# A change to a kernel

A Trainium2 kernel in Tile for eight cores. Each change is traced through the code before it is run; then its result is given, and at the end why.

## The inputs

From the reference program:

~~~python
kernel_name = 'mk_adj_resnorm_d1_adj_1024_871dae'
_drawn_inputs = setup_float32
def setup_float32(seed: int = 0):
    np.random.seed(seed)
    _w = jnp.asarray
    def _rec_inputs():
        import jax
        import jax.numpy as jnp
        _gk = jax.random.key(0)
        x = -0.0002928 + 1 * jax.random.normal(jax.random.fold_in(_gk, 1), (4096, 1024), jnp.float32)
        _a = jax.random.bernoulli(jax.random.fold_in(_gk, 2), 0.00195312, (4096, 4096))
        _af = _a.astype(jnp.float32)
        adj = _af
        return x, adj
    x, adj = _rec_inputs()
    def _L0_gnn_setup():
        import jax, jax.numpy as jnp
        import numpy as np
        N = 4096
        D_IN = 1024
        H = 16
        DH = D_IN // H
        ALPHA = 0.2
        MASK_VAL = -65500.0
        key = jax.random.key(0)
        ks = jax.random.split(key, 7)
        x = jax.random.normal(ks[0], (N, D_IN), dtype=jnp.float32)
        adj = jax.random.randint(ks[1], (N, N), 0, 2).astype(jnp.float32)
        s = 1.0 / np.sqrt(D_IN)
        W_seq = jax.random.normal(ks[2], (D_IN, D_IN), dtype=jnp.float32) * s
        a1 = jax.random.normal(ks[3], (DH,), dtype=jnp.float32) / np.sqrt(DH)
        a2 = jax.random.normal(ks[4], (DH,), dtype=jnp.float32) / np.sqrt(DH)
        W_out = jax.random.normal(ks[5], (D_IN, D_IN), dtype=jnp.float32) * s
        b_out = jax.random.normal(ks[6], (D_IN,), dtype=jnp.float32) * 0.01
        return {'x': x, 'adj': adj, 'W_seq': W_seq, 'a1': a1, 'a2': a2, 'W_out': W_out, 'b_out': b_out}
    _L0_gnn_all = _L0_gnn_setup()
    _L0_gnn_in = {k: v for k, v in _L0_gnn_all.items() if k in ('W_seq', 'a1', 'a2', 'W_out', 'b_out', )}
    del _L0_gnn_all
    return {
        "x": x,
        "adj": adj,
        "L0_gnn_W_seq": _L0_gnn_in["W_seq"],
        "L0_gnn_a1": _L0_gnn_in["a1"],
        "L0_gnn_a2": _L0_gnn_in["a2"],
        "L0_gnn_W_out": _L0_gnn_in["W_out"],
        "L0_gnn_b_out": _L0_gnn_in["b_out"],
    }
def setup_float32(seed=0):
    import zlib
    import numpy as np
    out = dict(_drawn_inputs(seed))
    spreads = {}
    factors = {'L0_gnn_b_out': 6.668}
    for name, (base, spread) in spreads.items():
        noise = np.random.default_rng([zlib.crc32(name.encode()), seed]).standard_normal(out[name].shape)
        drawn = base * np.exp(spread * noise) if base else spread * noise
        out[name] = jnp.asarray(drawn.astype(out[name].dtype))
    for name, factor in factors.items():
        out[name] = (out[name] * factor).astype(out[name].dtype)
    return out
def setup_inputs():
    return {k: jnp.asarray(v).astype(jnp.bfloat16) for k, v in setup_float32(0).items()}
~~~

## The kernel

This version passes the check below. Parts that the changes do not touch are left out, as marked.

~~~python
from collections import deque
import concourse.bass as bass
from concourse import mybir
from concourse.masks import make_identity
from concourse.replica_groups import get_cc_xor_peer_info
ALU = mybir.AluOpType
ACTF = mybir.ActivationFunctionType
AX = mybir.AxisListType
BF = mybir.dt.bfloat16
F32 = mybir.dt.float32
F16 = mybir.dt.float16
U32 = mybir.dt.uint32
U16 = mybir.dt.uint16
N, D, H, DH = 4096, 1024, 16, 64
RT = 4
ET = 9
K = 32
F = D + 2 * H
ALPHA = 0.2
MASK = 65500.0
ZS = 2
ZR = 8 * ZS
ZF = D + H + 16
SPREAD = 40.0
GROUPS = [list(range(8))]
def input_shard_spec():
    r = ("core_a", "core_b", "hbm")
    return {"x": (r, None), "adj": (r, None)}
def _rank0_route(arm):
    rank = arm.logical % 8
    peer = get_cc_xor_peer_info(arm.logical, rank, node_id_4=arm.node_id_4)
    route = dict(pid=peer.peer_pid, routing_id=peer.peer_routing_id, dma_engine_mask=peer.peer_dma_mask)
    return rank, route
def _arrivals_at_rank0():
    return [bin(get_cc_xor_peer_info(r, r, node_id_4=0).peer_dma_mask).count("1") for r in range(1, 8)]
def kernel(tc, ins, outs):
    nc = tc.nc
    x, adj = ins["x"], ins["adj"]
    w_seq, w_out = ins["L0_gnn_W_seq"], ins["L0_gnn_W_out"]
    a1, a2, b_out = ins["L0_gnn_a1"], ins["L0_gnn_a2"], ins["L0_gnn_b_out"]
    out = outs[0]
    table = nc.dram_tensor("seq_table", [8, 512, F], U16)
    table_rows = table[:, :, :].flatten().rearrange("(a b) -> a b", b=F)
    lands = [nc.dram_tensor(f"land{t}", [8, 128, D], BF) for t in range(RT)]
    zpart = nc.dram_tensor("zero_partials", [8, ZR, ZF], BF)
    s2h = nc.dram_tensor("score2_by_head", [H, N], F32)
    s1d = nc.dram_tensor("score1_by_tile", [RT, 128, H], F32)
    fin = nc.dram_tensor("dense_rows", [RT, 128, D], BF)
    landf = nc.dram_tensor("dense_all", [8, RT, 128, D], BF)
    rank = nc.sync.partition_id()
    on0 = rank == 0
    ET_ = mybir.EngineType
# ... lines 53 to 59 left out
    ):
        nc.scalar.preload_act_table_set("natural_log_exp_and_others")
        xt = [cp.tile([128, D], BF, name=f"x{t}") for t in range(RT)]
        wseq = wp.tile([128, 8, D], BF, name="wseq", tag="b16", bufs=2)
        WT = wp.tile([128, 8, 8, 128], BF, name="WT", tag="b16", bufs=2)
        ad = [wp.tile([128, N], BF, name=f"ad{t}", tag="b8", bufs=10) for t in range(RT)]
        wv = w_seq[:, :].rearrange("(k p) n -> p k n", p=128)
        def load_x(t):
            nc.sync.dma_start(out=xt[t][:], in_=x[t * 128:(t + 1) * 128, :])
        def load_adj(t):
            nc.sync.dma_start(out=ad[t][:], in_=adj[t * 128:(t + 1) * 128, :])
        acol = cp.tile([128, 2], BF, name="acol")
# ... lines 72 to 83 left out
        bo = cp.tile([2, D], BF, name="bo")
        nc.vector.memset(bo[:], 1.0)
        nc.scalar.dma_start(out=bo[0:1, :], in_=b_out[:].unsqueeze(0))
        ident = cp.tile([128, 128], BF, name="ident")
        make_identity(nc, ident[:])
        ablk = cp.tile([128, 2, 2], BF, name="ablk")
        nc.vector.memset(ablk[:], 0.0)
        seg_iota = cp.tile([128, 256], BF, name="seg_iota")
        nc.gpsimd.iota(seg_iota[:], [[1, 256]], base=1, channel_multiplier=0, allow_small_or_imprecise_dtypes=True)
        seg_base = cp.tile([128, 16, 8], BF, name="seg_base")
        nc.gpsimd.iota(seg_base[:], [[256, 16], [0, 8]], base=0, channel_multiplier=0, allow_small_or_imprecise_dtypes=True)
        upper = cp.tile([128, 128], BF, name="upper")
        nc.gpsimd.memset(upper[:], 1.0)
        nc.gpsimd.affine_select(out=upper[:], in_=upper[:], compare_op=ALU.is_gt, fill=0.0, base=0, pattern=[[1, 128]], channel_multiplier=-1)
        iota_e = cp.tile([128, ET * 128], F16, name="iota_e")
        nc.gpsimd.iota(iota_e[:], [[1, ET * 128]], base=0, channel_multiplier=0, allow_small_or_imprecise_dtypes=True)
        iota_k = cp.tile([128, K], F32, name="iota_k")
        nc.gpsimd.iota(iota_k[:], [[1, K]], base=0, channel_multiplier=0, allow_small_or_imprecise_dtypes=True)
        epos = cp.tile([128, ET], F32, name="epos")
        nc.gpsimd.iota(epos[:], [[128, ET]], base=0, channel_multiplier=1, allow_small_or_imprecise_dtypes=True)
        ones_r = cp.tile([2, 128], BF, name="ones_r")
        nc.vector.memset(ones_r[:], 1.0)
        ones32 = cp.tile([32, 128], F32, name="ones32")
        nc.vector.memset(ones32[:], 1.0)
        identf = cp.tile([128, 128], F32, name="identf")
        nc.vector.tensor_copy(identf[:], ident[:])
        ones_f = cp.tile([128, 128], F32, name="ones_f")
        nc.gpsimd.memset(ones_f[:], 1.0)
        ones_b = cp.tile([128, 128], BF, name="ones_b")
        nc.gpsimd.memset(ones_b[:], 1.0)
        minus = cp.tile([128, ZR], BF, name="minus")
        nc.gpsimd.memset(minus[:], -1.0)
        degs = cp.tile([128, RT], F32, name="degs")
        esum = cp.tile([128, 2], F32, name="esum")
        zfb = cp.tile([128, RT + 1], BF, name="zfb")
        nc.gpsimd.memset(zfb[:], 0.0)
        zone = cp.tile([128, RT, ZS], F32, name="zone")
        zbad = cp.tile([128, 1], F32, name="zbad")
        s1zone = cp.tile([128, ZS * H], F32, name="s1zone")
        s1zall = cp.tile([128, 8, ZS * H], F32, name="s1zall")
        V = cp.tile([128, RT, K + 1 + H], F32, name="V")
        mine = cp.tile([128, RT, F], U16, name="mine")
        s2v = mine[:, :, D:F].bitcast(F32)
        s2own = cp.tile([128, RT, H], F32, name="s2own")
        s2all = cp.tile([128, 8, RT, H], F32, name="s2all")
        wa = cp.tile([128, 8, 2, 8, 2], BF, name="wa")
        wout = wp.tile([128, 8, D], BF, name="wout", tag="b16", bufs=2)
        xT = [None] * RT
        def x_transpose(t):
            pt = ps.tile([128, 8, 128], BF, name="sm")
            for k in range(8):
                nc.tensor.transpose(pt[:, k, :], xt[t][:, k * 128:(k + 1) * 128], ident[:])
            xT[t] = wp.tile([128, 8, 128], BF, name=f"xT{t}")
            nc.scalar.copy(xT[t][:], pt[:])
        def fold_scores(fill):
            pwa = ps.tile([128, 8, 8, 2, 2], F32, name="sm")
            for g in range(4):
                pt = pb.tile([128, 2, 8, 128], BF, name="mm")
# ... lines 142 to 153 left out
        def fold_mm(pwa, g):
            for k in (2 * g, 2 * g + 1):
                for c in range(8):
                    nc.tensor.matmul(pwa[:, k, c, :, :].rearrange("p a b -> p (a b)"), WT[:, k, c, :], ablk[:].rearrange("p a b -> p (a b)"), start=True, stop=True)
        def project_seq(t):
            sq = pb.tile([128, D], F32, name="mm")
            for k in range(8):
                for hf in range(2):
                    nc.tensor.matmul(sq[:, hf * 512:(hf + 1) * 512], xT[t][:, k, :], wseq[:, k, hf * 512:(hf + 1) * 512], start=(k == 0), stop=(k == 7))
            dst = mine[:, t, 0:D].bitcast(BF)
            nc.scalar.copy(dst.rearrange("p (d h) -> p h d", h=H), sq[:].rearrange("p (h d) -> p h d", h=H))
        def project_scores(t):
            sp = ps.tile([128, 2, H], F32, name="sm")
            for k in range(8):
                nc.tensor.matmul(sp[:].rearrange("p a b -> p (a b)"), xT[t][:, k, :], wa[:, k, :, :, :].rearrange("p q c b -> p (q c b)"), start=(k == 0), stop=(k == 7))
            nc.scalar.copy(s2v[:, t, :], sp[:, 1, :])
            nc.scalar.copy(s2own[:, t, :], sp[:, 1, :])
            nc.scalar.copy(V[:, t, K + 1:], sp[:, 0, :])
        st = [dict() for _ in range(RT)]
        s1e = [cp.tile([128, ET, H], F32, name=f"s1e{t}") for t in range(RT)]
        jidx = [cp.tile([128, ET], U32, name=f"ji{t}") for t in range(RT)]
        onehot = [cp.tile([128, ET, 128], BF, name=f"oh{t}") for t in range(RT)]
        def encode(t, eng, lo=0, hi=16):
            e3 = ad[t][:].rearrange("p (s c) -> p s c", s=16)[:, lo:hi, :]
            eng.tensor_tensor(e3, e3, seg_iota[:].unsqueeze(1).to_broadcast([128, hi - lo, 256]), ALU.mult)
        def segment(t, s):
            if s == 0:
                st[t]["sl"] = wp.tile([128, 16, 8], BF, name="sl", bufs=RT)
            nc.vector.max(st[t]["sl"][:, s, :], ad[t][:, s * 256:(s + 1) * 256])
        def slots(t):
            sl = st[t]["sl"]
            mk = wp.tile([128, 16, 8], BF, name="mk", bufs=2)
            slg = wp.tile([128, 16, 8], F32, name="slg", bufs=2)
            deg = degs[:, t:t + 1]
            degb = wp.tile([128, 1], BF, name="degb", bufs=4)
            half = wp.tile([128, 1], F32, name="half", bufs=4)
            nc.vector.tensor_scalar(mk[:], sl[:], 0.0, None, ALU.is_gt)
            yield 1
            nc.vector.tensor_reduce(deg, mk[:].rearrange("p a b -> p (a b)"), AX.X, ALU.add)
            nc.vector.tensor_tensor(mk[:], mk[:], seg_base[:], ALU.mult)
            nc.vector.tensor_copy(degb[:], deg)
            nc.vector.tensor_tensor(slg[:], sl[:], mk[:], ALU.add)
            nc.vector.tensor_scalar(half[:], deg, 0.5, -0.5, ALU.mult, ALU.add)
            st[t].update(degb=degb, half=half)
            yield 1
            cur = slg[:].rearrange("p a b -> p (a b)")
            for r in range(K // 8):
                nc.vector.max(V[:, t, 8 * r:8 * r + 8], cur)
                yield 1
                if r < K // 8 - 1:
                    nx = wp.tile([128, 128], F32, name="nx", bufs=4)
                    nc.vector.match_replace(nx[:], V[:, t, 8 * r:8 * r + 8], cur, 0.0)
                    cur = nx[:]
                    yield 1
        def ranges(t):
            half = st[t]["half"]
            po = ps.tile([128, 512], F32, name="sm")
            nc.tensor.matmul(po[:, 0:1], upper[:], st[t]["degb"][:], start=True, stop=True)
            yield 1
            nmid = wp.tile([128, 1], F32, name="nmid", bufs=4)
            nc.vector.scalar_tensor_tensor(nmid[:], po[:, 0:1], -1.0, half[:], ALU.mult, ALU.subtract)
            nc.vector.tensor_copy(V[:, t, K:K + 1], po[:, 0:1])
            dist = wp.tile([128, ET * 128], F16, name="dist", bufs=2)
            nc.scalar.activation(dist[:], iota_e[:], ACTF.Abs, bias=nmid[:])
            vh = wp.tile([128, 2, K + 1 + H], BF, name="vh", bufs=2)
            yield 1
            nc.vector.tensor_copy(vh[:, 0, :], V[:, t, :])
            yield 1
            nc.vector.tensor_tensor(vh[:, 1, :], V[:, t, :], vh[:, 0, :], ALU.subtract)
            yield 3
            OT = wp.tile([128, ET, 128], BF, name="OT", bufs=2)
            nc.vector.tensor_scalar(OT[:].rearrange("p a b -> p (a b)"), dist[:], half[:], None, ALU.is_le)
            st[t].update(OT=OT, vh=vh)
        def spread(t):
            OT, vh = st[t]["OT"], st[t]["vh"]
            ev = ps.tile([128, ET, K + 1 + H], F32, name="sm")
            for e in range(ET):
                for q in range(2):
                    nc.tensor.matmul(ev[:, e, :], OT[:, e, :], vh[:, q, :], start=(q == 0), stop=(q == 1))
            pt = pb.tile([128, 2048], BF, name="mm")
            for e in range(ET):
                nc.tensor.transpose(pt[:, e * 128:(e + 1) * 128], OT[:, e, :], ident[:])
            nc.scalar.copy(s1e[t][:], ev[:, :, K + 1:])
            nc.scalar.copy(onehot[t][:].rearrange("p a b -> p (a b)"), pt[:, 0:ET * 128])
            st[t]["ev"] = ev
            yield 5
        def pick(t):
            ev = st[t]["ev"]
            ke = wp.tile([128, ET], F32, name="ke", bufs=2)
            nc.vector.tensor_tensor(ke[:], epos[:], ev[:, :, K], ALU.subtract)
            yield 1
            sel = wp.tile([128, ET, K], F32, name="sel", bufs=2)
            nc.vector.tensor_tensor(sel[:], iota_k[:].unsqueeze(1).to_broadcast([128, ET, K]), ke[:].unsqueeze(2).to_broadcast([128, ET, K]), ALU.is_equal)
            yield 1
            nc.vector.tensor_tensor(sel[:], sel[:], ev[:, :, 0:K], ALU.mult)
            yield 1
            jf = wp.tile([128, ET], F32, name="jf", bufs=2)
            nc.vector.tensor_reduce(jf[:], sel[:], AX.X, ALU.add)
            yield 1
            nc.vector.tensor_scalar(jidx[t][:], jf[:], 1.0, 0.0, ALU.subtract, ALU.max)
        mbc = cp.tile([128, 2 * H], F32, name="mbc")
        def score_range():
            mm2 = wp.tile([128, 2, H], F32, name="mm2")
            s2r = s2all[:].rearrange("p r t h -> p h (r t)")
            nc.vector.tensor_reduce(mm2[:, 1, :], s2r, AX.X, ALU.min)
            nc.vector.tensor_reduce(mm2[:, 0, :], s2r, AX.X, ALU.max)
            nc.vector.tensor_scalar(mm2[:, 1, :], mm2[:, 1, :], -1.0, None, ALU.mult)
            pm = ps.tile([32, 128], F32, name="sm")
            nc.tensor.transpose(pm[:], mm2[:].rearrange("p a b -> p (a b)"), identf[:])
            yield 3
            mx = wp.tile([32, 1], F32, name="mx")
            nc.vector.tensor_reduce(mx[:], pm[:], AX.X, ALU.max)
            yield 1
            dg = wp.tile([32, 32], F32, name="dg")
            nc.vector.tensor_scalar(dg[:], identf[0:32, 0:32], mx[:], None, ALU.mult)
            pm2 = ps.tile([128, 32], F32, name="sm")
            nc.tensor.matmul(pm2[:], ones32[:], dg[:], start=True, stop=True)
            yield 3
            nc.vector.tensor_copy(mbc[:], pm2[:])
        zb = wp.tile([128, 8 * D], BF, name="zb", tag="b16", bufs=2)
        zoff = [0]
        def carve(parts, n, dt=BF):
            m = n * (2 if dt == F32 else 1)
            a = zb[0:parts, zoff[0]:zoff[0] + m]
            zoff[0] += m
            return a.bitcast(F32) if dt == F32 else a
        def by_head(ap):
            return ap.rearrange("p (s h) -> p s h", h=H)
        zsb, zr = carve(ZR, ZF), carve(ZR, ZF)
        zoneT = carve(ZR, RT * 128).rearrange("p (t i) -> p t i", t=RT)
        zwide = carve(128, RT * ZR).rearrange("p (t s r) -> p t s r", t=RT, s=ZS)
        W = carve(128, RT * ZR * H).rearrange("p (t f) -> p t f", t=RT)
        def enc_sums():
            for hf in range(2):
                c = slice(2048 * (1 - hf), 2048 * (2 - hf))
                nc.scalar.activation(zb[:, 0:2048], ad[3][:, c], ACTF.Copy, accum_out=esum[:, hf:hf + 1])
        def zero_rows():
            zr1 = wp.tile([128, RT, ZS, H], F32, name="zr1")
            zr2 = wp.tile([128, ZS * H], F32, name="zr2")
            nc.vector.tensor_scalar(zfb[:, 0:3], degs[:, 0:3], 0.0, None, ALU.is_equal)
            nc.vector.tensor_tensor(esum[:, 0:1], esum[:, 0:1], esum[:, 1:2], ALU.add)
            yield 1
            nc.vector.tensor_scalar(zfb[:, 3:4], esum[:, 0:1], 0.0, None, ALU.is_equal)
            pz = pb.tile([128, 512], F32, name="mm")
            nc.tensor.matmul(pz[:, 0:RT + 1], upper[:], zfb[:], start=True, stop=False)
            for k in range(1, RT + 1):
                nc.tensor.matmul(pz[:, k:RT + 1], ones_b[:], zfb[:, 0:RT + 1 - k], start=False, stop=(k == RT))
            yield 3
            for s in range(ZS):
                nc.vector.scalar_tensor_tensor(zone[:, :, s], pz[:, 0:RT], float(s), zfb[:, 0:RT], ALU.is_equal, ALU.mult)
            nc.vector.tensor_scalar(zbad[:], pz[:, RT:RT + 1], float(ZS), None, ALU.is_gt)
            yield 1
            for s in range(ZS):
                nc.vector.tensor_tensor(zr1[:, :, s, :], V[:, :, K + 1:], zone[:, :, s:s + 1].to_broadcast([128, RT, H]), ALU.mult)
            yield 1
            nc.vector.tensor_reduce(zr2[:], zr1[:].rearrange("p t s h -> p (s h) t"), AX.X, ALU.add)
            pz = pb.tile([128, 512], F32, name="mm")
            nc.tensor.matmul(pz[:, 0:ZS * H], ones_f[:], zr2[:], start=True, stop=True)
            yield 3
            nc.vector.tensor_copy(s1zone[:], pz[:, 0:ZS * H])
        def check_edges(t):
            if t == 0:
                st[0]["chk"] = pb.tile([ZR, 512], F32, name="mm")
            for c in range(8):
                nc.tensor.matmul(st[0]["chk"][:], ones_b[:, 0:ZR], ad[t][:, c * 512:(c + 1) * 512], start=(t == 0 and c == 0), stop=False)
        def check_listed(t):
            nc.tensor.matmul(st[0]["chk"][:, 0:128], minus[:], st[t]["sl"][:].rearrange("p a b -> p (a b)"), start=False, stop=False)
        def check_counts():
            over = wp.tile([128, 3, RT], F32, name="over")
            ovb = wp.tile([128, RT], BF, name="ovb")
            nc.vector.tensor_tensor(over[:, 0, :], degs[:], V[:, :, K], ALU.add)
            nc.vector.tensor_scalar(over[:, 1, :], degs[:], float(K), zbad[:], ALU.is_gt, ALU.add)
            yield 1
            nc.vector.tensor_scalar(over[:, 0, :], over[:, 0, :], float(ET * 128), None, ALU.is_gt)
            yield 1
            nc.vector.tensor_tensor(ovb[:], over[:, 0, :], over[:, 1, :], ALU.add)
            chk = st[0]["chk"]
            nc.tensor.matmul(chk[:, 0:RT], ones_b[:, 0:ZR], ovb[:], start=False, stop=True)
            missed = carve(ZR, 1, F32)
            junk = carve(ZR, 512)
            nc.scalar.activation(junk, chk[:], ACTF.Copy, accum_out=missed)
            rng = carve(ZR, H, F32)
            nc.vector.tensor_tensor(rng, mbc[0:ZR, 0:H], mbc[0:ZR, H:2 * H], ALU.add)
            yield 1
            wide = carve(ZR, 1, F32)
            nc.vector.tensor_reduce(wide, rng, AX.X, ALU.max)
            yield 1
            nc.vector.tensor_scalar(wide, wide, SPREAD, None, ALU.is_gt)
            st[0]["flags"] = (wide, missed)
        def zero_partials():
            zm = carve(128, ZR * H, F32)
            nc.vector.tensor_tensor(by_head(zm), by_head(s1zall[:].rearrange("p r f -> p (r f)")), mbc[:, 0:H].unsqueeze(1).to_broadcast([128, ZR, H]), ALU.add)
            am = carve(128, RT * H, F32)
            nc.vector.tensor_tensor(by_head(am), s2own[:], mbc[:, 0:H].unsqueeze(1).to_broadcast([128, RT, H]), ALU.subtract)
            A, C = carve(128, RT * H), carve(128, RT * H)
            nc.scalar.activation(A, am, ACTF.Exp)
            nc.scalar.activation(C, am, ACTF.Exp, scale=ALPHA)
            ba, ea = carve(128, ZR * H, F32), carve(128, ZR * H, F32)
            nc.vector.tensor_scalar(ba, zm, 1.0 - ALPHA, 0.0, ALU.mult, ALU.min)
            nc.vector.tensor_scalar(ea, zm, ALPHA - 1.0, 0.0, ALU.mult, ALU.min)
            B, E = carve(128, ZR * H), carve(128, ZR * H)
            nc.scalar.activation(B, ba, ACTF.Exp)
            nc.scalar.activation(E, ea, ACTF.Exp)
            yield 2
            ce = carve(128, RT * ZR * H)
            def outer(o, a, b):
                nc.vector.tensor_tensor(o.rearrange("p t (s h) -> p t s h", h=H), by_head(b).unsqueeze(1).to_broadcast([128, RT, ZR, H]), by_head(a).unsqueeze(2).to_broadcast([128, RT, ZR, H]), ALU.mult)
            ce = ce.rearrange("p (t f) -> p t f", t=RT)
            outer(W, A, B)
            yield 1
            outer(ce, C, E)
            yield 1
            nc.vector.tensor_tensor(W, W, ce, ALU.max)
        def zero_sums():
            pn = pb.tile([ZR, H, DH], F32, name="mm")
            for h in range(H):
                for t in range(RT):
                    nc.tensor.matmul(pn[:, h, :], by_head(W[:, t, :])[:, :, h], mine[:, t, 0:D].bitcast(BF).rearrange("p (d h) -> p d h", h=H)[:, :, h], start=(t == 0), stop=(t == RT - 1))
            pd = ps.tile([ZR, ZR, H], F32, name="sm")
            for t in range(RT):
                nc.tensor.matmul(pd[:].rearrange("p s h -> p (s h)"), ones_b[:, 0:ZR], W[:, t, :], start=(t == 0), stop=(t == RT - 1))
            nc.scalar.copy(zsb[:, 0:D].rearrange("p (d h) -> p h d", h=H), pn[:])
            yield 2
            wide, missed = st[0]["flags"]
            nc.vector.tensor_tensor(zsb[:, D + H:D + H + 1], wide, missed, ALU.add)
            dz = carve(ZR, ZR * H, F32)
            nc.vector.tensor_tensor(by_head(dz), pd[:], identf[0:ZR, 0:ZR].unsqueeze(2).to_broadcast([ZR, ZR, H]), ALU.mult)
            yield 1
            with nc.allow_low_precision("denominator partials are summed in float32 and rounded once"):
                nc.vector.tensor_reduce(zsb[:, D:D + H], dz.rearrange("p (s h) -> p h s", h=H), AX.X, ALU.add)
        def zero_map():
            nc.vector.tensor_copy(zwide, zone[:].unsqueeze(3).to_broadcast([128, RT, ZS, 8]))
            pt = ps.tile([ZR, RT, 128], BF, name="sm")
            for t in range(RT):
                nc.tensor.transpose(pt[:, t, :], zwide[:, t, :, :].rearrange("p s r -> p (s r)"), ident[:])
            nc.scalar.copy(zoneT, pt[:])
        CH = 3
        def gathers(t):
            gs = []
            for c in range(ET // CH):
                G = wp.tile([128, CH, F], U16, name="G", tag="b8", bufs=10)
                for q in range(CH):
                    e = CH * c + q
                    nc.gpsimd.indirect_dma_start(G[:, q, :], None, table_rows, bass.IndirectOffsetOnAxis(ap=jidx[t][:, e:e + 1], axis=0), bounds_check=N - 1, oob_is_err=False)
                gs.append(G)
            st[t]["gs"] = gs
        def weigh(t, parts=1):
            u = wp.tile([128, ET, H], F32, name="u", bufs=2)
            lm = wp.tile([128, ET, H], F32, name="lm", bufs=2)
            w = wp.tile([128, ET, H], BF, name="w", bufs=3)
            st[t]["w"] = w
            nc.vector.tensor_tensor(lm[:], s1e[t][:], mbc[:, 0:H].unsqueeze(1).to_broadcast([128, ET, H]), ALU.add)
            nc.vector.scalar_tensor_tensor(lm[:], lm[:], ALPHA, lm[:], ALU.mult, ALU.max)
            for p in range(parts):
                for c in range(p * 3 // parts, (p + 1) * 3 // parts):
                    cs = slice(CH * c, CH * c + CH)
                    nc.vector.tensor_tensor(u[:, cs, :], st[t]["gs"][c][:, :, D:F].bitcast(F32), s1e[t][:, cs, :], ALU.add)
                ps_ = slice(p * ET // parts, (p + 1) * ET // parts)
                yield 1
                nc.vector.scalar_tensor_tensor(u[:, ps_, :], u[:, ps_, :], ALPHA, u[:, ps_, :], ALU.mult, ALU.max)
                yield 1
                nc.vector.tensor_tensor(u[:, ps_, :], u[:, ps_, :], lm[:, ps_, :], ALU.subtract)
                nc.scalar.activation(w[:, ps_, :], u[:, ps_, :], ACTF.Exp)
                yield 2
        on_pool = [(2, 7), (2, 8), (3, 6), (3, 7), (3, 8)]
        def pool_scale(t):
            for u, e in on_pool:
                if u == t:
                    gv = st[t]["gs"][e // CH][:, e % CH, 0:D].bitcast(BF).rearrange("p (d h) -> p d h", h=H)
                    nc.gpsimd.tensor_tensor(gv, gv, st[t]["w"][:, e, :].unsqueeze(1).to_broadcast([128, DH, H]), ALU.mult)
        def attend(t, e):
            if e == 0:
                st[t]["acc"] = pb.tile([128, D], F32, name="mm")
                st[t]["den"] = ps.tile([128, H], F32, name="sm")
            acc, den, w, G = st[t]["acc"], st[t]["den"], st[t]["w"], st[t]["gs"][e // CH]
            q = e % CH
            gv = G[:, q, 0:D].bitcast(BF).rearrange("p (d h) -> p d h", h=H)
            if (t, e) not in on_pool:
                nc.vector.tensor_tensor(gv, gv, w[:, e, :].unsqueeze(1).to_broadcast([128, DH, H]), ALU.mult)
            for hf in range(2):
                nc.tensor.matmul(acc[:, hf * 512:(hf + 1) * 512], onehot[t][:, e, :], G[:, q, hf * 512:(hf + 1) * 512].bitcast(BF), start=(e == 0), stop=False)
            nc.tensor.matmul(den[:], onehot[t][:, e, :], w[:, e, :], start=(e == 0), stop=False)
        def add_zero_rows(t):
            acc, den = st[t]["acc"], st[t]["den"]
            for hf in range(2):
                nc.tensor.matmul(acc[:, hf * 512:(hf + 1) * 512], zoneT[:, t, :], zr[:, hf * 512:(hf + 1) * 512], start=False, stop=True)
            nc.tensor.matmul(den[:], zoneT[:, t, :], zr[:, D:D + H], start=False, stop=True)
        def normalize(t):
            add_zero_rows(t)
            rd = wp.tile([128, H], F32, name="rd", bufs=2)
            nc.vector.tensor_scalar(rd[:], st[t]["den"][:], 1e-30, None, ALU.max)
            nc.vector.reciprocal(rd[:], rd[:])
            hid = wp.tile([128, D], BF, name="hid", bufs=2)
            nc.vector.tensor_tensor(hid[:].rearrange("p (h d) -> p d h", h=H), st[t]["acc"][:].rearrange("p (d h) -> p d h", h=H), rd[:].unsqueeze(1).to_broadcast([128, DH, H]), ALU.mult)
            st[t]["hid"] = hid
            hidden_T(t)
        def hidden_T(t):
            hid = st[t]["hid"]
            pt = ps.tile([128, 8, 128], BF, name="sm")
            for k in range(8):
                nc.tensor.transpose(pt[:, k, :], hid[:, k * 128:(k + 1) * 128], ident[:])
            hT = wp.tile([128, 8, 128], BF, name="hT", bufs=2)
            nc.scalar.copy(hT[:], pt[:])
            st[t]["hT"] = hT
        def outproj(t, parts, between=lambda: None, wout=wout):
            hT = st[t]["hT"]
            neg = wp.tile([128, D], F32, name="neg")
            ex = wp.tile([128, D], BF, name="ex", bufs=2)
            n = D // parts
            pos = []
            for p in range(parts):
                po = pb.tile([128, n], F32, name="mm")
                pos.append(po)
                for k in range(8):
                    for q in range(0, n, 512):
                        nc.tensor.matmul(po[:, q:q + 512], hT[:, k, :], wout[:, k, p * n + q:p * n + q + 512], start=(k == 0), stop=False)
                for q in range(0, n, 512):
                    nc.tensor.matmul(po[:, q:q + 512], ones_r[:], bo[:, p * n + q:p * n + q + 512], start=False, stop=True)
                sl = slice(p * n, (p + 1) * n)
                nc.scalar.activation(neg[:, sl], po[:], ACTF.Relu, scale=-1.0, bias=1.0)
                between()
                nc.scalar.activation(ex[:, sl], neg[:, sl], ACTF.Exp, scale=-1.0)
            st[t].update(po=pos, ex=ex)
        def residual(t, parts=1):
            po, ex = st[t]["po"], st[t]["ex"]
            y = wp.tile([128, D], BF, name="y", bufs=2)
            sm = wp.tile([128, 6], F32, name="sm6", bufs=2)
            for p in range(parts):
                sl = slice(p * D // parts, (p + 1) * D // parts)
                nc.vector.tensor_tensor(y[:, sl], po[p][:], ex[:, sl], ALU.max)
                nc.vector.scalar_tensor_tensor(y[:, sl], y[:, sl], 1.0, xt[t][:, sl], ALU.mult, ALU.add, accum_out=sm[:, 4 + p:5 + p])
            if parts == 2:
                nc.vector.tensor_tensor(sm[:, 4:5], sm[:, 4:5], sm[:, 5:6], ALU.add)
            nc.vector.tensor_scalar(sm[:, 1:2], sm[:, 4:5], -1.0 / D, None, ALU.mult)
            nc.scalar.activation(ex[:], y[:], ACTF.Square, bias=sm[:, 1:2], accum_out=sm[:, 2:3])
            st[t].update(y=y, sm=sm)
        def variance(t):
            sm = st[t]["sm"]
            nc.vector.tensor_scalar(sm[:, 2:3], sm[:, 2:3], 1.0 / D, 1e-5, ALU.mult, ALU.add)
            nc.scalar.activation(sm[:, 2:3], sm[:, 2:3], ACTF.Ln)
            nc.scalar.activation(sm[:, 3:4], sm[:, 2:3], ACTF.Exp, scale=-0.5)
        def scale(t):
            y, sm = st[t]["y"], st[t]["sm"]
            o = wp.tile([128, D], BF, name="o", bufs=3)
            nc.vector.tensor_scalar(o[:], y[:], sm[:, 1:2], sm[:, 3:4], ALU.add, ALU.mult)
            st[t]["o"] = o
        def dense(buf, hid, xf):
            wo = buf[:].rearrange("p (k n) -> p k n", k=8)
            nc.sync.dma_start(out=wo, in_=w_out[:, :].rearrange("(k p) n -> p k n", p=128))
            st[RT:] = [dict(hid=hid)]
            xt[RT:] = [xf]
            hidden_T(RT)
            outproj(RT, 1, wout=wo)
            residual(RT)
            variance(RT)
            scale(RT)
        with tc.collective(replica_groups=GROUPS, shared_outs=[table[:, :, :], s2all[:], s1zall[:]], sems=RT + 2) as cc:
            def send(t):
                return cc.remote_dma_broadcast_einops(table[:, t * 128:(t + 1) * 128, :], mine[:, t, :], remote_sem=cc.sems[t], repeat="R p f -> S R p f")
            fillers = deque()
            def fill(n):
                for _ in range(n):
                    if fillers:
                        fillers.popleft()()
            def run(*stages):
                for stage in stages:
                    for n in stage:
                        fill(n)
            def merge(*stages):
                live = list(stages)
                while live:
                    for stage in list(live):
                        n = next(stage, None)
                        if n is None:
                            live.remove(stage)
                        else:
                            yield n - 1
            def queue_tile(t, enc):
                if enc:
                    for lo in range(8 if t == 3 else 0, 16, 4):
                        fillers.append(lambda lo=lo: encode(t, nc.vector, lo, lo + 4))
                for q in range(16):
                    fillers.append(lambda q=q: segment(t, q))
            def project(t):
                project_seq(t)
                project_scores(t)
# ... lines 540 to 554 left out
            send(1)
            check_edges(0)
            project(2)
            send(2)
            project(3)
            inc2 = cc.remote_dma_broadcast_einops(s2all[:].rearrange("p r t h -> p r (t h)"), s2own[:].rearrange("p t h -> p (t h)"), remote_sem=cc.sems[RT], repeat="R p f -> S p R f")
            send(3)
            fill(99)
            queue_tile(2, True)
            run(slots(1))
            fill(99)
            queue_tile(3, True)
            run(slots(2))
            check_edges(1)
            check_edges(2)
            enc_sums()
            run(merge(ranges(0), ranges(1), zero_rows()), spread(0), merge(pick(0), spread(1)))
            inc3 = cc.remote_dma_broadcast_einops(s1zall[:], s1zone[:], remote_sem=cc.sems[RT + 1], repeat="R p f -> S p R f")
            zero_map()
            cc.wait_inc(cc.sems[RT], inc2, acquire=[s2all[:]])
            fill(99)
            rng = score_range()
            fillers.extend([lambda: next(rng, None)] * 4)
            run(merge(pick(1), slots(3)))
            fill(99)
            for t in range(RT):
                cc.wait_inc(cc.sems[t], inc, acquire=[table[:, t * 128:(t + 1) * 128, :]])
            cc.wait_inc(cc.sems[RT + 1], inc3, acquire=[s1zall[:]])
        arrivals = _arrivals_at_rank0()
        out_v = out[:, :].rearrange("(r t p) f -> t r p f", t=RT, p=128)
        gathers(0)
        gathers(1)
        nc.gpsimd.dma_start(out=wout[:], in_=w_out[:, :].rearrange("(k p) n -> p k n", p=128))
        with tc.collective(replica_groups=GROUPS, shared_outs=[l[:, :, :] for l in lands] + [zpart[:, :, :]], sems=RT + 7) as cc:
            def ship(t):
                o = st[t]["o"]
                for arm in tc.SwitchCoreId([mybir.EngineType.Pool], n=128):
                    rank, route = _rank0_route(arm)
                    if rank:
                        cc.remote_dma(lands[t][rank, :, :], o[:], remote_sem=cc.sems[t + rank - 1 if t == RT - 1 else t], **route)
                    elif t == 0:
                        cc.wait_entry_barrier(synchronizes=[lands[t][:, :, :]])
                nc.sync.dma_start(out=out_v[t][0], in_=o[:], cond=on0, cond_hint=True)
            def store(t):
                if t < RT - 1:
                    for arm in tc.SwitchCoreId([mybir.EngineType.Pool], n=128):
                        if arm.logical % 8 == 0:
                            cc.wait_inc(cc.sems[t], sum(arrivals), acquire=[lands[t][:, :, :]])
                    nc.sync.dma_start(out=out_v[t][1:8], in_=lands[t][1:8, :, :], cond=on0, cond_hint=True)
                else:
                    for r in range(1, 8):
                        for arm in tc.SwitchCoreId([mybir.EngineType.Pool], n=128):
                            if arm.logical % 8 == 0:
                                cc.wait_inc(cc.sems[t + r - 1], arrivals[r - 1], acquire=[lands[t][r, :, :]])
                        nc.sync.dma_start(out=out_v[t][r], in_=lands[t][r, :, :], cond=on0, cond_hint=True)
            attends = deque(lambda e=e: attend(0, e) for e in range(ET))
            first = weigh(0, 3)
            fillers.extend(([lambda: next(first, None)] * 3 + [lambda: attends.popleft()()] * 3) * 3)
            run(merge(ranges(2), ranges(3)))
            check_edges(3)
            for t in range(RT):
                check_listed(t)
            run(merge(spread(2), check_counts()), pick(2), zero_partials(), spread(3), pick(3))
            fill(99)
            gathers(2)
            run(merge(zero_sums(), weigh(1)))
            incz = cc.remote_dma_broadcast_einops(zpart[:, :, :], zsb, remote_sem=cc.sems[RT + 6], repeat="R p f -> S R p f")
            gathers(3)
            cc.wait_inc(cc.sems[RT + 6], incz, acquire=[zpart[:, :, :]])
            for s in range(ZS):
                nc.sync.dma_start(out=zr[s * 8:(s + 1) * 8, :], in_=zpart[:, bass.ds(rank * ZS + s, 1), :].squeeze(1))
            for e in range(7):
                attend(1, e)
            normalize(0)
            for e in range(7, ET):
                attend(1, e)
            run(weigh(2))
            pool_scale(2)
            outproj(0, 1)
            for t in range(1, RT + 1):
                def edges(lo, hi):
                    if t + 1 < RT:
                        for e in range(lo, hi):
                            attend(t + 1, e)
                edges(0, 1)
                if t > 1:
                    variance(t - 2)
                edges(1, 2)
                if t == RT - 1:
                    outproj(t - 1, 1, lambda: normalize(t))
                elif t < RT:
                    normalize(t)
                edges(2, 3)
                if t > 1:
                    scale(t - 2)
                    ship(t - 2)
                edges(3, 6)
                if t + 2 < RT:
                    run(weigh(t + 2))
                    pool_scale(t + 2)
                edges(6, 9)
                if t > 1:
                    store(t - 2)
                residual(t - 1, 2 if t == RT else 1)
                if t < RT and t != RT - 2:
                    outproj(t, 2 if t == RT - 1 else 1)
            variance(RT - 1)
            scale(RT - 1)
            ship(RT - 1)
            store(RT - 1)
        pf = pb.tile([1, 512], F32, name="mm")
        nc.tensor.matmul(pf[:, 0:1], zr[:, D + H:D + H + 1], ones_b[0:ZR, 0:1], start=True, stop=True)
        flag = cp.tile([1, 1], U32, name="flag")
        nc.vector.tensor_scalar(flag[:], pf[0:1, 0:1], 0.0, None, ALU.is_gt)
        rv = nc.values_load(flag[0:1, 0:1], min_val=0, max_val=1)
        with tc.If(rv > 0):
            bufA = wp.tile([128, 8 * D], BF, name="bufA", tag="b16", bufs=2)
            bufB = wp.tile([128, 8 * D], BF, name="bufB", tag="b16", bufs=2)
            rows = [wp.tile([128, RT, D], BF, name=f"rows{r}", tag="b8", bufs=10) for r in range(8)]
            am1 = wp.tile([128, N], BF, name="am1", tag="b8", bufs=10)
            prob = wp.tile([128, N], BF, name="prob", tag="b8", bufs=10)
# ... lines 676 to 679 left out
            for c in range(4):
                pt = pb.tile([H, 8, 128], F32, name="mm")
# ... lines 682 to 686 left out
            s1c = wp.tile([128, H], F32, name="s1c")
            stat = wp.tile([128, 3], F32, name="stat")
            hidf = wp.tile([128, D], BF, name="hid", bufs=2)
            xf = wp.tile([128, D], BF, name="ex", bufs=2)
            with tc.For_i(0, RT, 1) as i:
# ... lines 692 to 695 left out
                for h in range(H):
# ... lines 697 to 704 left out
                    acc = pb.tile([128, 512], F32, name="mm")
                    for c in range(4):
                        pt = ps.tile([128, 8, 128], BF, name="sm")
# ... lines 708 to 710 left out
                        pT = wp.tile([128, 8, 128], BF, name="hT", bufs=2)
# ... lines 712 to 720 left out
            with tc.collective(replica_groups=GROUPS, shared_outs=[landf[:, :, :, :]], sems=1) as cc:
                for t in range(RT):
                    inc = cc.remote_dma_broadcast_einops(landf[:, t, :, :], done[:, t, :], remote_sem=cc.sems[0], repeat="R p f -> S R p f")
                cc.wait_inc(cc.sems[0], RT * inc, acquire=[landf[:, :, :, :]])
            for t in range(RT):
                nc.sync.dma_start(out=out_v[t], in_=landf[:, t, :, :])
~~~

## The check

Each version is built for the chip and then run in the instruction-level simulator with its race detector on. The run must end, and the outputs must be finite and agree with the reference within bounds. A version can fail by a data race, a semaphore race, a deadlock, NaN or inf, wrong values, a read of memory that it has not written, or a refusal by the build. The simulator fills memory that was never written with NaN and refuses most reads of bytes that still belong to an earlier tile. Tile gives a tile its slot at its first write; tiles of one tag take their slots in the order in which the code first writes them, while other ready work may be reordered; a deadlock over slots is found when the kernel is built.

## Change 1, to the kernel above

~~~diff
--- before.py
+++ after.py
@@ -283,10 +283,9 @@
         zoneT = carve(ZR, RT * 128).rearrange("p (t i) -> p t i", t=RT)
         zwide = carve(128, RT * ZR).rearrange("p (t s r) -> p t s r", t=RT, s=ZS)
         W = carve(128, RT * ZR * H).rearrange("p (t f) -> p t f", t=RT)
-        def enc_sums():
-            for hf in range(2):
-                c = slice(2048 * (1 - hf), 2048 * (2 - hf))
-                nc.scalar.activation(zb[:, 0:2048], ad[3][:, c], ACTF.Copy, accum_out=esum[:, hf:hf + 1])
+        def enc_sum(hf):
+            c = slice(2048 * (1 - hf), 2048 * (2 - hf))
+            nc.scalar.activation(zb[:, 0:2048], ad[3][:, c], ACTF.Copy, accum_out=esum[:, hf:hf + 1])
         def zero_rows():
             zr1 = wp.tile([128, RT, ZS, H], F32, name="zr1")
             zr2 = wp.tile([128, ZS * H], F32, name="zr2")
@@ -343,18 +342,23 @@
         def zero_partials():
             zm = carve(128, ZR * H, F32)
             nc.vector.tensor_tensor(by_head(zm), by_head(s1zall[:].rearrange("p r f -> p (r f)")), mbc[:, 0:H].unsqueeze(1).to_broadcast([128, ZR, H]), ALU.add)
+            yield 0
             am = carve(128, RT * H, F32)
             nc.vector.tensor_tensor(by_head(am), s2own[:], mbc[:, 0:H].unsqueeze(1).to_broadcast([128, RT, H]), ALU.subtract)
-            A, C = carve(128, RT * H), carve(128, RT * H)
-            nc.scalar.activation(A, am, ACTF.Exp)
-            nc.scalar.activation(C, am, ACTF.Exp, scale=ALPHA)
             ba, ea = carve(128, ZR * H, F32), carve(128, ZR * H, F32)
             nc.vector.tensor_scalar(ba, zm, 1.0 - ALPHA, 0.0, ALU.mult, ALU.min)
             nc.vector.tensor_scalar(ea, zm, ALPHA - 1.0, 0.0, ALU.mult, ALU.min)
+            A, C = carve(128, RT * H), carve(128, RT * H)
             B, E = carve(128, ZR * H), carve(128, ZR * H)
+            nc.scalar.activation(A, am, ACTF.Exp)
             nc.scalar.activation(B, ba, ACTF.Exp)
+            nc.scalar.activation(C, am, ACTF.Exp, scale=ALPHA)
             nc.scalar.activation(E, ea, ACTF.Exp)
-            yield 2
+            yield 1
+            check_edges(3)
+            for t in range(RT):
+                check_listed(t)
+            yield 1
             ce = carve(128, RT * ZR * H)
             def outer(o, a, b):
                 nc.vector.tensor_tensor(o.rearrange("p t (s h) -> p t s h", h=H), by_head(b).unsqueeze(1).to_broadcast([128, RT, ZR, H]), by_head(a).unsqueeze(2).to_broadcast([128, RT, ZR, H]), ALU.mult)
@@ -388,15 +392,14 @@
                 nc.tensor.transpose(pt[:, t, :], zwide[:, t, :, :].rearrange("p s r -> p (s r)"), ident[:])
             nc.scalar.copy(zoneT, pt[:])
         CH = 3
-        def gathers(t):
-            gs = []
-            for c in range(ET // CH):
+        def gathers(t, chunks=range(ET // CH)):
+            gs = st[t].setdefault("gs", [])
+            for c in chunks:
                 G = wp.tile([128, CH, F], U16, name="G", tag="b8", bufs=10)
                 for q in range(CH):
                     e = CH * c + q
                     nc.gpsimd.indirect_dma_start(G[:, q, :], None, table_rows, bass.IndirectOffsetOnAxis(ap=jidx[t][:, e:e + 1], axis=0), bounds_check=N - 1, oob_is_err=False)
                 gs.append(G)
-            st[t]["gs"] = gs
         def weigh(t, parts=1):
             u = wp.tile([128, ET, H], F32, name="u", bufs=2)
             lm = wp.tile([128, ET, H], F32, name="lm", bufs=2)
@@ -415,7 +418,7 @@
                 nc.vector.tensor_tensor(u[:, ps_, :], u[:, ps_, :], lm[:, ps_, :], ALU.subtract)
                 nc.scalar.activation(w[:, ps_, :], u[:, ps_, :], ACTF.Exp)
                 yield 2
-        on_pool = [(2, 7), (2, 8), (3, 6), (3, 7), (3, 8)]
+        on_pool = [(3, 3), (3, 4), (3, 5)]
         def pool_scale(t):
             for u, e in on_pool:
                 if u == t:
@@ -439,14 +442,12 @@
                 nc.tensor.matmul(acc[:, hf * 512:(hf + 1) * 512], zoneT[:, t, :], zr[:, hf * 512:(hf + 1) * 512], start=False, stop=True)
             nc.tensor.matmul(den[:], zoneT[:, t, :], zr[:, D:D + H], start=False, stop=True)
         def normalize(t):
-            add_zero_rows(t)
             rd = wp.tile([128, H], F32, name="rd", bufs=2)
             nc.vector.tensor_scalar(rd[:], st[t]["den"][:], 1e-30, None, ALU.max)
             nc.vector.reciprocal(rd[:], rd[:])
             hid = wp.tile([128, D], BF, name="hid", bufs=2)
             nc.vector.tensor_tensor(hid[:].rearrange("p (h d) -> p d h", h=H), st[t]["acc"][:].rearrange("p (d h) -> p d h", h=H), rd[:].unsqueeze(1).to_broadcast([128, DH, H]), ALU.mult)
             st[t]["hid"] = hid
-            hidden_T(t)
         def hidden_T(t):
             hid = st[t]["hid"]
             pt = ps.tile([128, 8, 128], BF, name="sm")
@@ -455,32 +456,26 @@
             hT = wp.tile([128, 8, 128], BF, name="hT", bufs=2)
             nc.scalar.copy(hT[:], pt[:])
             st[t]["hT"] = hT
-        def outproj(t, parts, between=lambda: None, wout=wout):
+        def outproj(t, hf, wout=wout):
             hT = st[t]["hT"]
-            neg = wp.tile([128, D], F32, name="neg")
-            ex = wp.tile([128, D], BF, name="ex", bufs=2)
-            n = D // parts
-            pos = []
-            for p in range(parts):
-                po = pb.tile([128, n], F32, name="mm")
-                pos.append(po)
-                for k in range(8):
-                    for q in range(0, n, 512):
-                        nc.tensor.matmul(po[:, q:q + 512], hT[:, k, :], wout[:, k, p * n + q:p * n + q + 512], start=(k == 0), stop=False)
-                for q in range(0, n, 512):
-                    nc.tensor.matmul(po[:, q:q + 512], ones_r[:], bo[:, p * n + q:p * n + q + 512], start=False, stop=True)
-                sl = slice(p * n, (p + 1) * n)
-                nc.scalar.activation(neg[:, sl], po[:], ACTF.Relu, scale=-1.0, bias=1.0)
-                between()
-                nc.scalar.activation(ex[:, sl], neg[:, sl], ACTF.Exp, scale=-1.0)
-            st[t].update(po=pos, ex=ex)
+            if hf == 0:
+                st[t]["po"] = pb.tile([128, D], F32, name="mm")
+                st[t]["ex"] = wp.tile([128, D], BF, name="ex", bufs=2)
+            po, ex = st[t]["po"], st[t]["ex"]
+            neg = wp.tile([128, 512], F32, name="neg", bufs=2)
+            c = slice(512 * hf, 512 * hf + 512)
+            for k in range(8):
+                nc.tensor.matmul(po[:, c], hT[:, k, :], wout[:, k, c], start=(k == 0), stop=False)
+            nc.tensor.matmul(po[:, c], ones_r[:], bo[:, c], start=False, stop=True)
+            nc.scalar.activation(neg[:], po[:, c], ACTF.Relu, scale=-1.0, bias=1.0)
+            nc.scalar.activation(ex[:, c], neg[:], ACTF.Exp, scale=-1.0)
         def residual(t, parts=1):
             po, ex = st[t]["po"], st[t]["ex"]
             y = wp.tile([128, D], BF, name="y", bufs=2)
             sm = wp.tile([128, 6], F32, name="sm6", bufs=2)
             for p in range(parts):
                 sl = slice(p * D // parts, (p + 1) * D // parts)
-                nc.vector.tensor_tensor(y[:, sl], po[p][:], ex[:, sl], ALU.max)
+                nc.vector.tensor_tensor(y[:, sl], po[:, sl], ex[:, sl], ALU.max)
                 nc.vector.scalar_tensor_tensor(y[:, sl], y[:, sl], 1.0, xt[t][:, sl], ALU.mult, ALU.add, accum_out=sm[:, 4 + p:5 + p])
             if parts == 2:
                 nc.vector.tensor_tensor(sm[:, 4:5], sm[:, 4:5], sm[:, 5:6], ALU.add)
@@ -503,6 +498,7 @@
             st[RT:] = [dict(hid=hid)]
             xt[RT:] = [xf]
             hidden_T(RT)
+            outproj(RT, 0, wout=wo)
             outproj(RT, 1, wout=wo)
             residual(RT)
             variance(RT)
@@ -567,24 +563,28 @@
             run(slots(2))
             check_edges(1)
             check_edges(2)
-            enc_sums()
-            run(merge(ranges(0), ranges(1), zero_rows()), spread(0), merge(pick(0), spread(1)))
-            inc3 = cc.remote_dma_broadcast_einops(s1zall[:], s1zone[:], remote_sem=cc.sems[RT + 1], repeat="R p f -> S p R f")
-            zero_map()
+            run(merge(ranges(0), ranges(1)))
+            enc_sum(0)
+            run(spread(0))
+            enc_sum(1)
+            run(merge(pick(0), spread(1)))
+            nc.scalar.dma_start(out=wout[:], in_=w_out[:, :].rearrange("(k p) n -> p k n", p=128))
             cc.wait_inc(cc.sems[RT], inc2, acquire=[s2all[:]])
             fill(99)
             rng = score_range()
             fillers.extend([lambda: next(rng, None)] * 4)
-            run(merge(pick(1), slots(3)))
+            run(merge(pick(1), zero_rows(), slots(3)))
             fill(99)
             for t in range(RT):
                 cc.wait_inc(cc.sems[t], inc, acquire=[table[:, t * 128:(t + 1) * 128, :]])
+            gathers(0, [0])
+            inc3 = cc.remote_dma_broadcast_einops(s1zall[:], s1zone[:], remote_sem=cc.sems[RT + 1], repeat="R p f -> S p R f")
+            zero_map()
             cc.wait_inc(cc.sems[RT + 1], inc3, acquire=[s1zall[:]])
         arrivals = _arrivals_at_rank0()
         out_v = out[:, :].rearrange("(r t p) f -> t r p f", t=RT, p=128)
-        gathers(0)
+        gathers(0, [1, 2])
         gathers(1)
-        nc.gpsimd.dma_start(out=wout[:], in_=w_out[:, :].rearrange("(k p) n -> p k n", p=128))
         with tc.collective(replica_groups=GROUPS, shared_outs=[l[:, :, :] for l in lands] + [zpart[:, :, :]], sems=RT + 7) as cc:
             def ship(t):
                 o = st[t]["o"]
@@ -610,58 +610,61 @@
             attends = deque(lambda e=e: attend(0, e) for e in range(ET))
             first = weigh(0, 3)
             fillers.extend(([lambda: next(first, None)] * 3 + [lambda: attends.popleft()()] * 3) * 3)
-            run(merge(ranges(2), ranges(3)))
-            check_edges(3)
-            for t in range(RT):
-                check_listed(t)
-            run(merge(spread(2), check_counts()), pick(2), zero_partials(), spread(3), pick(3))
-            fill(99)
+            run(merge(ranges(2), zero_partials(), ranges(3)))
+            run(merge(spread(2), check_counts()), pick(2), zero_sums(), spread(3), pick(3))
+            incz = cc.remote_dma_broadcast_einops(zpart[:, :, :], zsb, remote_sem=cc.sems[RT + 6], repeat="R p f -> S R p f")
             gathers(2)
-            run(merge(zero_sums(), weigh(1)))
-            incz = cc.remote_dma_broadcast_einops(zpart[:, :, :], zsb, remote_sem=cc.sems[RT + 6], repeat="R p f -> S R p f")
             gathers(3)
             cc.wait_inc(cc.sems[RT + 6], incz, acquire=[zpart[:, :, :]])
             for s in range(ZS):
                 nc.sync.dma_start(out=zr[s * 8:(s + 1) * 8, :], in_=zpart[:, bass.ds(rank * ZS + s, 1), :].squeeze(1))
-            for e in range(7):
-                attend(1, e)
-            normalize(0)
-            for e in range(7, ET):
-                attend(1, e)
-            run(weigh(2))
-            pool_scale(2)
-            outproj(0, 1)
-            for t in range(1, RT + 1):
+            fill(99)
+            run(weigh(1))
+            for t in range(1, RT):
+                order = [e for e in range(ET) if (t, e) not in on_pool] + [e for u, e in on_pool if u == t]
                 def edges(lo, hi):
-                    if t + 1 < RT:
-                        for e in range(lo, hi):
-                            attend(t + 1, e)
-                edges(0, 1)
+                    for e in order[lo:hi]:
+                        attend(t, e)
+                if t == 1:
+                    add_zero_rows(0)
+                edges(0, 2)
+                normalize(t - 1)
+                edges(2, 3)
+                if t > 1:
+                    residual(t - 2)
+                hidden_T(t - 1)
+                edges(3, 5)
+                outproj(t - 1, 0)
                 if t > 1:
                     variance(t - 2)
-                edges(1, 2)
-                if t == RT - 1:
-                    outproj(t - 1, 1, lambda: normalize(t))
-                elif t < RT:
-                    normalize(t)
-                edges(2, 3)
+                edges(5, 6)
+                outproj(t - 1, 1)
                 if t > 1:
                     scale(t - 2)
                     ship(t - 2)
-                edges(3, 6)
-                if t + 2 < RT:
-                    run(weigh(t + 2))
-                    pool_scale(t + 2)
-                edges(6, 9)
+                edges(6, 8)
+                if t + 1 < RT:
+                    run(weigh(t + 1))
+                    pool_scale(t + 1)
+                edges(8, 9)
+                add_zero_rows(t)
                 if t > 1:
                     store(t - 2)
-                residual(t - 1, 2 if t == RT else 1)
-                if t < RT and t != RT - 2:
-                    outproj(t, 2 if t == RT - 1 else 1)
-            variance(RT - 1)
-            scale(RT - 1)
-            ship(RT - 1)
-            store(RT - 1)
+            t = RT - 1
+            normalize(t)
+            hidden_T(t)
+            residual(t - 1)
+            outproj(t, 0)
+            variance(t - 1)
+            outproj(t, 1)
+            scale(t - 1)
+            ship(t - 1)
+            store(t - 1)
+            residual(t, 2)
+            variance(t)
+            scale(t)
+            ship(t)
+            store(t)
         pf = pb.tile([1, 512], F32, name="mm")
         nc.tensor.matmul(pf[:, 0:1], zr[:, D + H:D + H + 1], ones_b[0:ZR, 0:1], start=True, stop=True)
         flag = cp.tile([1, 1], U32, name="flag")
~~~

### Trace

1. The hunks, in the diff's order.
 - `enc_sums` becomes `enc_sum(hf)`: `zb[:, 0:2048]`, `esum`.
 - `zero_partials`: carves reordered, a `yield 0`, and `check_edges(3)` with the `check_listed` calls moved in (PSUM `chk`).
 - `gathers(t, chunks)`: tag `b8`, list `gs`.
 - `on_pool` is now tile 3, edges 3 to 5.
 - `normalize` loses `add_zero_rows` and `hidden_T`.
 - `outproj(t, hf)`: one `po` of [128, D]; `neg` is [128, 512] with two buffers.
 - `residual` and `dense` follow.
 - First collective: `wout` load on ACT, `zero_rows` later, `gathers(0, [0])` before `inc3`.
 - Second collective: `zero_sums` and `incz` earlier, main loop rewritten.

2. Tag `b16`, two slots: `wseq`, `WT`, then `zb`, then `wout`. Could `wout` now overtake `zb`? The code still writes `zb` first, in `enc_sum(0)`; the `nc.scalar.dma_start(out=wout[:]...` comes after `enc_sum(1)`. The last printed reader of `wseq` is `project(3)`, earlier; `WT` is read in `fold_mm` (`fold_scores` is partly left out). Two tiles, two slots, no cycle.

3. Carves. Fixed ones end at 1056 + 1056 + 512 + 64 + 1024 = 3712. `zero_partials` now runs first: zm 4224, am 4352, ba and ea 5376, A and C 5504, B and E 6016, ce 7040. `check_counts`: missed 7042, junk 7554, rng 7586, wide 7588. `dz` ends at 8100, below 8192. Every F32 offset is an even count of 2-byte elements, hence 4-byte aligned. The junk of `enc_sum` covers 0 to 2048 and precedes every use of `zsb`; it also initializes the unused tail columns of `zsb` that the broadcast reads.

4. Does `enc_sum` read a settled `ad[3]`? `queue_tile(3, True)` adds 2 encodes and 16 segments; `run(slots(2))` pops 9, so the upper half is encoded first. The lower half's encoding is in lines left out; a row sum is zero exactly when the row is empty, encoded or not. `zero_rows` adds the two `esum` columns after both calls. It needs `degs[:, 0:3]`, ready from `slots(0)` to `slots(2)` (the call for 0 is left out), and score columns of `V` from `project_scores`. It no longer needs anything from `slots(3)`.

5. `zero_rows` merged with `pick(1)` and `slots(3)`: its two `yield 3` pop 2 fillers each, exactly the four `next(rng)` calls. `s2all` has been acquired before. In PSUM `sm`, ev(1) and `pm` coexist; ev(0) was finished by `pick(0)`. In `mm`, `chk` and successive `pz` coexist. `mbc` is complete before `zero_partials` uses it.

6. First collective: `gathers(0, [0])` reads `table_rows`. Are the remote rows there? The loop `cc.wait_inc(cc.sems[t], inc, acquire=[table[:, t * 128:...` has run for all four tiles, and the acquires span all 512 rows per rank. `jidx[0]` was written in `pick(0)`. `s1zone` is written by `zero_rows` before `inc3`. Its wait follows the send on every core, and nothing before the send waits for a peer's `inc3`, so no cross-core cycle appears.

7. Filler count in the second collective: 18 entries. merge(ranges(2), zero_partials, ranges(3)) pops 2 + 2, since the `yield 0` becomes -1 and pops nothing: 4. merge(spread(2), check_counts): 4, total 8. `pick(2)`: 12. `zero_sums`: 15. `spread(3)` pops the remaining 3. So every `attend(0, e)` is traced before `gathers(2)`, and the later `fill(99)` is empty.

8. Tag `b8`, ten slots: four `ad` and six G. `gathers(2)` and the first chunk of `gathers(3)` replace the four `ad`; the last two replace chunks 0 and 1 of tile 0. `check_edges(3)`, the last `ad[3]` reader, ran in `zero_partials`; the attends of tile 0 ran by step 7. Nothing later holds those slots. `gs` order stays 0, 1, 2.

9. `chk` group: `check_edges(3)` and `check_listed` finish before `check_counts` starts, as the first merge is drained. `start=False` keeps the sum. `zero_sums` needs `st[0]["flags"]`, set in `check_counts`, drained before; `W` is final when `zero_partials` ends.

10. PSUM `mm`: buffer counts are in lines left out. The old code's peak was acc(1), po(0), acc(2), three tiles, at `edges(0, 1)` for t = 1. New t = 2: acc(1), po(0), acc(2) until `normalize(1)` and `residual(0)`; again three. t = 3: acc(2), po(1), acc(3). In the earlier part: acc(0), `chk`, pt of `spread(2)`, as before; then acc(0), `pn`. `den` pairs and one `hidden_T` tile never exceed two `sm` tiles, because `normalize` reads the old `den` first.

11. Main loop, t = 1: `add_zero_rows(0)` follows the `zr` loads; then edges 0 to 8 in slices 0-2, 2-3, 3-5, 5-6, 6-8, 8-9, all nine once. For t = 3 the order is 0, 1, 2, 6, 7, 8, 3, 4, 5: `start=(e == 0)` is still first, so the bits, which the Trainium skill's PSUM page says `first_mm` clears per bank, are cleared once only. `pool_scale(3)` is traced at t = 2 after `weigh(3)`; its operands G and w are in SBUF, as GpSimd requires. `add_zero_rows(t)` closes each of tiles 1 to 3.

12. `outproj` halves: 512 F32 columns are one bank each, so the second half's `start` leaves the first half alone. `residual` reads `po[:, sl]` after both. Tiles 0, 1, 2, 3 each get residual, variance, scale, ship, store once, in that order. `dense` calls both halves and its own `hidden_T`. `ex`, `y`, `sm6` keep at most two live.

13. Cross-core: `incz` is sent before the Pool gathers and its wait; rank 0's `store(t)` waits need only peers' `ship(t)`, which wait on no later store. Semaphore indices reach RT + 6 = 10, within RT + 7.

14. No fault follows from the printed lines. The riskiest new access is the gather of `table` inside the first collective, closed by the four acquiring `wait_inc` calls ahead of it; second is the earlier `gathers(3)`, closed by the count in step 7. The forecast is a pass, with residual doubt from PSUM buffer counts not printed.

Verdict before the run: it passes the check (chance of passing: 85 in 100).

### Result

The version passed the check.

## Why change 1 passed

A near version deadlocked:

~~~text
concourse.bass_interp.DeadlockException: Deadlock detected!
Tile sm_1128 (needed by I-1129, InstMatmult from kernel.py::232) is waiting for a slot of tag 'sm' (without tag= or offset=, a tile's tag is its name) of pool 'small' (bufs=2); all of that tag's slots are held by sm_1121, sm_971.
If the tiles on a line above must be live at the same time, raise bufs= for their tag or give some of them another tag.
Core 0, ins I-1130, InstMatmult from kernel.py::232 deadlocked waiting for instruction I-1129, InstMatmult from kernel.py::232 to start in instruction I-1130
[cut]
~~~

From that version to this one:

~~~diff
--- before.py
+++ after.py
@@ -612,5 +612,5 @@
             fillers.extend(([lambda: next(first, None)] * 3 + [lambda: attends.popleft()()] * 3) * 3)
             run(merge(ranges(2), zero_partials(), ranges(3)))
-            run(merge(spread(2), check_counts()), pick(2), merge(zero_sums(), spread(3)), pick(3))
+            run(merge(spread(2), check_counts()), pick(2), zero_sums(), spread(3), pick(3))
             incz = cc.remote_dma_broadcast_einops(zpart[:, :, :], zsb, remote_sem=cc.sems[RT + 6], repeat="R p f -> S R p f")
             gathers(2)
~~~

The tight place is tag `sm`, `bufs=2` by the message, from `attend(0, 0)` to `normalize(0)`. Throughout that stretch `den` of tile 0 holds one slot, so every other `sm` tile must be finished with before the next is written. The stages `zero_sums(), spread(3)` in sequence ensure it for `pd`: the reader of `pd`, the product into `dz`, is traced before `spread(3)` first writes `ev`.

The near version had `merge(zero_sums(), spread(3))`. There `zero_sums` stops at `yield 2` with `pd` written and unread, and `spread(3)` then asks for a third slot. The ids fit: `sm_1121` as `pd`, four matmuls, the copy to `zsb`, one addition from the popped `weigh` filler, then `sm_1128` as `ev` and I-1129. `sm_971` is likely `den`.

How the wait closes is cut from the message. Likely: the ACT copy to `s1e` waits for `ev`; the last `Exp` of `weigh(0, 3)` is traced behind it; an `attend` multiply on the Vector engine needs that `w`; and `dz`, which would free `pd`, is traced behind the multiply.

The deciding rule, a tile waits for its tag's slots, comes from the message. No program of the near version reaches a chip.

The trace in hindsight. The forecast was right. The "no longer" of step 4 is loose: the old `zero_rows` was traced before `slots(3)` and needed nothing from it. The filler counts recount as written: 4, 8, 12, 15, then the last 3; the carves do end at 8100. Step 7 supports the slot reuse in step 8. The gap is `sm`: step 10 tests that tag only for the main loop, and step 14 ranks the `table` gather first, so `pd`, `ev` and `den` around `zero_sums` and `spread(3)` were never counted. Step 10 rested on left-out `mm` buffer counts, step 2 partly on `fold_scores`, step 4 partly on left-out encodes; the pass settles these for the simulator.

To carry over. When stages are merged or reordered while a long-lived PSUM tile holds a slot, count the tag's tiles at every yield, and check that each tile's last reader is traced before the first write that needs its slot.
